# A change to a kernel

A Trainium2 kernel in raw Bass. Each change is traced through the code before it is run; then its result is given, and at the end why.

## The inputs

The reference program's inputs, by name, type and shape:

~~~text
L0_attn_u: float32 [8, 512, 512]
L0_attn_in_proj_w: float32 [2368, 512]
L0_attn_conv_w: float32 [1280, 4]
L0_attn_conv_b: float32 [1280]
L0_attn_dt_bias: float32 [64]
L0_attn_A_log: float32 [64]
L0_attn_D: float32 [64]
L0_attn_norm_weight: float32 [1024]
L0_attn_out_proj_w: float32 [512, 1024]
L0_ffn_gate_up_packed: int32 [2816, 64]
L0_ffn_gate_up_scales: float16 [4, 2816]
L0_ffn_down_packed: int32 [512, 176]
L0_ffn_down_scales: float16 [11, 512]
~~~

## The kernel

This version passes the check below. Parts that the changes do not touch are left out, as marked.

~~~python
from contextlib import ExitStack
import numpy as np
import concourse.bass as bass
from concourse import mybir
ALU = mybir.AluOpType
ACT = mybir.ActivationFunctionType
AX = mybir.AxisListType
F32 = mybir.dt.float32
F16 = mybir.dt.float16
BF16 = mybir.dt.bfloat16
I32 = mybir.dt.int32
U16 = mybir.dt.uint16
RMAX = bass.bass_isa.ReduceOp.max
P = 128
NB = 8
L = 512
DM = 512
KT = DM // P
DI = 1024
CT = DI // P
NH = 64
HD = DI // NH
NS = 128
NP = NH // 2
CH = 64
NC = L // CH
NG = 4
LH = L // 2
SLOTS = NC * NG
TT = L // P
TAPS = 4
IN_COLS = NH + 2 * NS + 2 * DI
FI = 1408
# ... lines 34 to 40 stand in the diff
SPLIT_SLOT = {k + 1: (k,) for k in range(KT)}
DEC = 352
NEG = -1.0e30
LOG1P = [2.0 / (2 * k + 1) for k in range(8)]
HEAD = ["a0", "z1", "z2", "e0", "a1", "e1", "z3", "a2", "a3", "e2", "z4", "z5", "z6", "z7"]
TAIL = {"pro": ["x7", "z0"] + HEAD, "body": ["x7", "z0", "o3", "q3"] + HEAD, "last": ["o3", "q3"]}
# ... lines 47 to 51 left out
CONV_TILES = ["B", "C"] + [f"x{i}" for i in range(CT)]
# ... lines 53 to 55 left out
def need(eng, sem, value):
    if isinstance(value, int) and value <= 0:
        return
    eng.wait_ge(sem, value)
def banks_of(uses):
    return [i % 2 for i in range(len(uses))]
class Stage:
    def __init__(self, kind, b):
        self.kind = kind
        self.scan = b if kind != "pro" else None
        self.proj = {"pro": 0, "body": b + 1, "last": None}[kind]
        uses = {"pro": PRO_USES, "body": BODY_USES, "last": LAST_USES}
        uses = {k: u + [(SLOTS, name) for name in TAIL[k] if name[0] not in "ae" and name != "q3"] for k, u in uses.items()}
        self.uses, self.tail = uses[kind], TAIL[kind]
        pro, body = [[banks_of(uses[k]).count(i) for i in range(2)] for k in ("pro", "body")]
        self.base = [0, 0] if kind == "pro" else [b * body[i] + pro[i] for i in range(2)]
    def bank(self, name):
        at = [u for _, u in self.uses].index(name)
        banks = banks_of(self.uses)
        count = self.base[banks[at]] + banks[:at].count(banks[at])
        return banks[at], count, count + 1
    def at(self, slot):
        return [u for s, u in self.uses if s == slot]
    def before(self):
        return Stage("pro", 0) if isinstance(self.scan, int) and self.scan == 0 else Stage("body", self.scan - 1)
    def last_z(self):
        found = [self.bank(f"z{i}") for i in (CT - 2, CT - 1)]
        assert found[0][0] != found[1][0]
        return [(bk, full) for bk, _, full in found]
class Chain:
    def __init__(self, eng, sem, per, b):
        self.eng, self.sem, self.per, self.base, self.k = eng, sem, per, b * per, 0
    def step(self, ins, then=None):
        self.k += 1
        ins.then_inc(self.sem, 1)
        self.eng.wait_ge(self.sem, self.base + self.k)
        if then:
            then(self.eng)
    def end(self):
        assert self.k == self.per, (self.k, self.per)
def build(nc, u_t, u_tok, w_in_t, conv_w, conv_b, dt_bias, a_log, d_skip, norm_w, w_out_t,
          gu_words, gu_scales, dn_words, dn_scales, all_scales, c_sel, c_rhs, c_lhs, c_dec, c_ident, c_mask,
          c_shift, out, nb=NB):
    ctx = ExitStack()
    with ctx:
        def sem(name):
            return ctx.enter_context(nc.semaphore(name))
        cs_dram = nc.dram_tensor("cs_dram", [nb, 3 * NH, L], BF16, kind="Internal")
        ld_dram = nc.dram_tensor("ld_dram", [nb, 3, NP, 2, L], BF16, kind="Internal")
        x1_dram = nc.dram_tensor("x1_dram", [nb * L, DM], F32, kind="Internal")
        gu_dram = nc.dram_tensor("gu_dram", [2, KT, P, 2 * FI], F16, kind="Internal")
        dn_dram = nc.dram_tensor("dn_dram", [2, P, FT, DM], F16, kind="Internal")
# ... lines 108 to 114 left out
        ident = keep("ident", [P, P])
        half = keep("half", [P, 1])
        w_in_scale, w_in_undo = scal[:, 0:1], scal[:, 1:2]
        gu_in_scale, dn_in_scale = scal[:, 2:3], scal[:, 3:4]
        gate_undo, up_undo, down_undo = scal[:, 4:5], scal[:, 5:6], scal[:, 6:7]
        scratch1 = scal[:, 7:8]
        p1 = ExitStack()
        def sb(name, shape, dt=F32):
# ... lines 123 to 136 stand in the diff
        decay = sb("decay", [P, NG, CT, CH])
        mix = sb("mix", [P, NG, CT, CH])
        xpad = sb("xpad", [P, 2, NP, 2 * HD])
        xend = sb("xend", [P, NP, 2 * HD])
        state = sb("state", [P, DI])
# ... lines 142 to 145 left out
        yoff = sb("yoff", [P, CT, CH])
        y = sb("y", [P, 2, CT, CH])
        sq = sb("sq", [P, CT, CH])
# ... lines 149 to 162 stand in the diff
        cw = sb("cw", [P, 2 + CT, TAPS])
        cws = sb("cws", [P, 2 + CT, TAPS])
        cb = sb("cb", [P, 2 + CT])
        dskip = sb("dskip", [P, CT])
        normw = sb("normw", [P, CT])
        dtbias = sb("dtbias", [NH, 1])
        aneg = sb("aneg", [P, 1])
# ... lines 170 to 174 left out
        utmp = sb("utmp", [P, 2])
        msv = sb("msv", [P, TT])
        rinv = sb("rinv", [P, TT])
# ... lines 178 to 184 stand in the diff
        fw_scale = sb("fw_scale", [P, 2, DEC], F16)
        fw_mag = sb("fw_mag", [P, DEC], I32)
        fw_sign = sb("fw_sign", [P, DEC], I32)
        fw_w = sb("fw_w", [P, DEC])
# ... lines 189 to 196 stand in the diff
        gu_hi = sb2("gu_hi", [P, KT, 2 * FI], F16)
        gu_lo = sb2("gu_lo", [P, KT, 2 * FI], F16)
        dn_hi = sb2("dn_hi", [P, FT, DM], F16)
        dn_lo = sb2("dn_lo", [P, FT, DM], F16)
        xa = sb2("xa", [P, TT, DM])
        xt_hi = sb2("xt_hi", [P, KT, L], F16)
        xt_lo = sb2("xt_lo", [P, KT, L], F16)
# ... lines 204 to 216 left out
        p2.close()
        def bank(name):
            return ctx.enter_context(nc.psum_tensor(name, [P, 512], F32))
# ... lines 220 to 228 stand in the diff
        csp_in = sem("csp_in")
        parts_out = sem("parts_out")
        x1_out = [sem("x1_out0"), sem("x1_out1")]
        fw_in = [sem("fw_in0"), sem("fw_in1")]
        fw_out = [sem("fw_out0"), sem("fw_out1")]
        fw_chain = sem("fw_chain")
        fw_done = sem("fw_done")
        pro_dve = sem("pro_dve")
        pro_act = sem("pro_act")
        pro_pool = sem("pro_pool")
        u_max = sem("u_max")
# ... lines 240 to 243 left out
        in_full = [sem("in_full0"), sem("in_full1")]
        q3_full = sem("q3_full")
        q3_free = sem("q3_free")
        in_free = [sem("in_free0"), sem("in_free1")]
        tap3 = sem("tap3")
        conv_chain = sem("conv_chain")
        silu_done = sem("silu_done")
        dt_act = sem("dt_act")
        dt_dve = sem("dt_dve")
        t_full = sem("t_full")
        t_free = sem("t_free")
        d_full = sem("d_full")
        e_done = sem("e_done")
# ... lines 257 to 261 left out
        s_add = sem("s_add")
# ... lines 263 to 266 left out
        y_done = sem("y_done")
# ... lines 268 to 274 left out
        gw_in = sem("gw_in")
        xa_in = sem("xa_in")
        xr_in = [sem("xr_in0"), sem("xr_in1")]
        tr_full = sem("tr_full")
        xh_done = sem("xh_done")
        xl_done = sem("xl_done")
        g_full = sem("g_full")
        up_full = sem("up_full")
# ... lines 283 to 288 left out
        ms_done = sem("ms_done")
        ri_done = sem("ri_done")
        o_chain = sem("o_chain")
# ... lines 292 to 305 stand in the diff
        @block.sync
        def _(sp):
# ... lines 308 to 317 left out
            def store_parts(b):
                sp.wait_ge(dt_dve, (b + 1) * DT_STEPS)
                settled(sp)
                for half_ in range(2):
                    t, row = slice(half_ * LH, (half_ + 1) * LH), half_ * NH
                    sp.dma_start(cs_dram[b].rearrange("(r q) t -> q r t", r=3)[:, :, t], cs_parts[row:row + NH, :, :])\
                      .then_inc(parts_out, 16)
# ... lines 325 to 351 left out
            def load_fw(b, k):
                kind, i = fw_units[k]
# ... lines 354 to 356 left out
                if kind == "g":
                    cols = bass.ds(b * SLICE_G, DEC)
                    loads = (words, gu_words[:, cols]), (scales, gu_scales[:, cols])
                else:
                    cols = bass.ds(b * SLICE_D + i * (SLICE_D // 2), SLICE_D // 2)
                    loads = [(dst.rearrange("p (g n) -> p g n", g=FT), src[:, :, cols])
                             for dst, src in ((words, dn_words), (scales, dn_scales))]
                for dst, src in loads:
                    sp.dma_start(dst, src).then_inc(fw_in[k % 2], 16)
            def store_fw(b, k):
                kind, i = fw_units[k]
                sp.wait_ge(fw_done, b * 6 + k + 1)
                settled(sp)
                for part, w in enumerate((fw_hi, fw_lo)):
                    if kind == "g":
                        sp.dma_start(gu_dram[part, i][:, bass.ds(b * SLICE_G, DEC)], w[:, k % 2, :]).then_inc(fw_out[k % 2], 16)
                    else:
                        cols = bass.ds(b * SLICE_D + i * (SLICE_D // 2), SLICE_D // 2)
                        sp.dma_start(dn_dram[part][:, :, cols], w[:, k % 2, :].rearrange("p (g n) -> p g n", g=FT)).then_inc(fw_out[k % 2], 16)
# ... lines 376 to 378 left out
                store_fw(b, k)
            def load_head(b):
# ... lines 381 to 386 stand in the diff
                load_res(b, 1)
                load_fw(b, 0)
                load_fw(b, 1)
                for n in range(SLOTS):
# ... lines 391 to 396 stand in the diff
                        store_parts(b + 1)
                    if n == 30 and st.proj is not None:
                        load_head(b + 1)
                    for k, part in DECODE_AT[st.kind].get(n, []):
                        if part == 3:
                            next_fw(b, k)
                    for tt in range(2):
                        if f"o{tt}" in st.at(n):
                            store_x1(b, tt)
                            load_res(b, tt + 2)
                    if "o2" in st.at(n):
                        store_x1(b, 2)
# ... lines 409 to 428 stand in the diff
            load_head(0)
            body(Stage("body", 0))
            with sp.Fori(1, nb - 1) as i:
# ... lines 432 to 448 stand in the diff
                sp.dma_start(xr[:, tt % 2, :], x1_dram[bass.ds(f * L + tt * P, P), :]).then_inc(xr_in[tt % 2], 16)
            def ffn(f, last):
# ... lines 451 to 454 left out
                for tt in range(TT):
                    sp.wait_ge(o_done, f * TT + tt + 1)
                    settled(sp)
                    sp.dma_start(out[bass.ds(f * L + tt * P, P), :], xr[:, tt % 2, :]).then_inc(out_out[tt % 2], 16)
# ... lines 459 to 464 left out
            for k in range(2):
                sp.wait_ge(out_out[k], nb * 32)
        @block.tensor
        def _(pe):
            mm, tr = nc.tensor.matmul, nc.tensor.transpose
            def project(st, name):
                bk, free, _ = st.bank(name)
# ... lines 472 to 477 stand in the diff
                for k in range(KT):
                    for j, (w, u) in enumerate(passes):
                        last = mm(ps_in[bk][0:m, :], w[:, k, col:col + m], u[:, k, :],
                                  start=(k == 0 and j == 0), stop=(k == KT - 1 and j == 2))
                last.then_inc(in_full[bk], 1)
            def square_sum(st, tt):
                pe.wait_ge(sum_chain, (st.scan * NC + 2 * tt + 2) * 3)
                if tt == TT - 1:
                    pe.wait_ge(y1_done, (st.scan + 1) * 7)
                    mm(ps_yo[:, 0:1], ssum[:, tt * P:(tt + 1) * P], ones[:, :], start=True, stop=True).then_inc(q3_full, 1)
                    return
                bk, free, _ = st.bank(f"q{tt}")
                need(pe, in_free[bk], free)
                mm(ps_in[bk][:, 0:1], ssum[:, tt * P:(tt + 1) * P], ones[:, :], start=True, stop=True)\
                    .then_inc(in_full[bk], 1)
            def out_proj(st, tt):
                bk, free, _ = st.bank(f"o{tt}")
                pe.wait_ge(gate_done, st.scan * NC + 2 * tt + 2)
# ... lines 496 to 550 left out
            def from_before(b, c):
                pe.wait_ge(s_add, b * 14 + 2 * c)
# ... lines 553 to 557 left out
            def new_state(b, c):
                pe.wait_ge(xe_done, b * SLOTS + NG * c + NG)
                need(pe, s_add, b * 14 + 2 * c)
                need(pe, y1_done, b * 7 + c)
                if c == 0:
                    need(pe, q3_free, b)
                for h2, to in enumerate((ps_s, ps_yo)):
# ... lines 565 to 570 stand in the diff
                    c, g = n // NG, n % NG
                    if n + 3 < SLOTS:
                        exponents(b, n + 3)
                    if c + 1 < NC:
# ... lines 575 to 578 left out
                    within(b, n)
                    if g == 1 and c > 0:
# ... lines 581 to 586 stand in the diff
                    elif name[0] == "e":
# ... lines 588 to 610 stand in the diff
                for m in range(FT):
                    for off, banks, full, used in ((0, ps_g, g_full, sg_done), (FI, ps_u, up_full, hf_done)):
                        need(pe, used, f * FT + m - 1)
                        col = off + m * P
                        for k in range(KT):
                            for j, (w, x) in enumerate(((gu_hi, xt_hi), (gu_hi, xt_lo), (gu_lo, xt_hi))):
# ... lines 617 to 624 stand in the diff
                        if tt == 0:
                            pe.wait_ge(hh_done, f * FT + k + 1)
                            pe.wait_ge(hl_done, f * FT + k + 1)
                        for j, (h, w) in enumerate(((h_hi, dn_hi), (h_hi, dn_lo), (h_lo, dn_hi))):
                            last = mm(ps_n[tt % 2][:, :], h[:, k, t], w[:, k, :],
                                      start=(k == 0 and j == 0), stop=(k == FT - 1 and j == 2))
# ... lines 631 to 641 stand in the diff
            ffn(nb - 1, True)
        @block.scalar
        def _(act):
            ac = nc.scalar.activation
            def split_hi(b, before, tiles):
                act.wait_ge(u_scale, (b + 1) * 5)
                if before is not None:
                    for bk, count in before.last_z():
                        act.wait_ge(in_full[bk], count)
                for k in tiles:
                    ac(u_hi[:, k, :], u32[:, k, :], ACT.Identity, scale=uscale[:, 0:1]).then_inc(u_hi_done, 1)
            def take_dt(st):
                bk, _, full = st.bank("dt")
                act.wait_ge(in_full[bk], full)
# ... lines 656 to 659 left out
                last.then_inc(in_free[bk], 1)
# ... lines 661 to 663 left out
            def ln_dt(b):
                act.wait_ge(dt_dve, b * DT_STEPS + 15)
                ac(dtc[:, :], dta[:, :], ACT.Ln).then_inc(dt_act, 1)
            def take_conv(st, name):
                m = CONV_TILES.index(name)
                bk, _, full = st.bank(name)
                act.wait_ge(in_full[bk], full)
# ... lines 671 to 673 left out
            def silu_all(st):
                b = st.proj
                bk, _, count = st.bank(CONV_TILES[-1])
                act.wait_ge(in_free[bk], count)
                need(act, t_full, b * 32)
                need(act, yo_full, b * 7)
                need(act, xd_done, b * NC)
                ac(bc[:, :, :], pre[:, 0:2, :], ACT.Silu).then_inc(silu_done, 1)
                for h in range(2):
                    ac(xs[:, 4 * h:4 * h + 4, :], pre[:, 2 + 4 * h:6 + 4 * h, :], ACT.Silu).then_inc(silu_done, 1)
# ... lines 684 to 689 stand in the diff
                    act.wait_ge(sq_done, (st.scan + 1) * NC)
                ac(zg[:, int(name[1]), :], ps_in[bk][:, :], ACT.Silu, scale=uundo[:, 0:1]).then_inc(in_free[bk], 1)
            def use_in(st, slot):
                for name in st.at(slot):
# ... lines 694 to 697 left out
            def aux(b, c, at):
                use = AUX_ORDER[at]
                act.wait_ge(t_full, b * 32 + c * 4 + at + 1)
                if use < 2:
# ... lines 702 to 704 left out
                    for h2 in range(2):
                        rows = slice(h2 * CH, (h2 + 1) * CH)
                        src = ps_t[0:CH, :].rearrange("p (q h d) -> p q h d", h=2, d=HD)[:, :, h2, :]
# ... lines 708 to 724 left out
            def exp_group(b, n):
# ... lines 726 to 728 left out
                ac(decay[:, n % NG, :, :].rearrange("p a b -> p (a b)"), ps_d[n % 2][:, :], ACT.Exp).then_inc(e_done, 1)
            def body(st):
                b = st.scan
                for n in range(SLOTS):
# ... lines 733 to 742 left out
                    if st.proj is not None and n == 7:
                        exp_dt(st.proj)
# ... lines 745 to 752 stand in the diff
                    order.remove("z3")
                    order.insert(order.index("z4"), "z3")
                for name in order:
                    if name in CONV_TILES:
                        take_conv(st, name)
                        if st.kind == "body":
                            square(st.scan, NC - 1)
                        silu_all(st)
                    elif name[0] == "a":
                        aux(st.proj, 0, int(name[1]))
                    elif name[0] == "e":
# ... lines 764 to 796 stand in the diff
                        act.wait_ge(g_full, f * FT + m + 1)
                        need(act, hf_done, f * FT + m - 1)
                        ac(sg[:, m % 2, :], ps_g[m % 2][:, :], ACT.Silu, scale=gate_undo).then_inc(sg_done, 1)
                    if m >= 1:
                        act.wait_ge(hf_done, f * FT + m)
# ... lines 802 to 809 stand in the diff
                    ac(junk[:, :], ps_n[tt % 2][:, :], ACT.Square, scale=down_undo,
                       accum_out=ss2[:, tt % 2:tt % 2 + 1]).then_inc(ss_done, 1)
# ... lines 812 to 820 stand in the diff
            ffn(nb - 1, True)
        @block.vector
        def _(dve):
            v = nc.vector
            def measure_u(b):
                dve.wait_ge(u_in, (b + 1) * 16)
                need(dve, u_all, b)
                v.tensor_reduce(umax[:, :], u32[:, :, :], AX.XY, ALU.max, apply_absolute_value=True).then_inc(u_max, 1)
            def scale_u(b, before):
                ch = Chain(dve, u_scale, 5, b)
                dve.wait_ge(u_all, b + 1)
                if before is not None:
                    for bk, count in before.last_z():
                        dve.wait_ge(in_free[bk], count)
# ... lines 835 to 847 left out
            def taps(st, name):
                m = CONV_TILES.index(name)
                bk, _, _ = st.bank(name)
                at = st.proj * 20 + 2 * m
# ... lines 852 to 864 left out
            def dt_second(b, part):
                ch = Chain(dve, dt_dve, DT_STEPS, b)
                ch.k = DT_PART[part]
                if part == 0:
                    dve.wait_ge(dt_act, b * 2 + 1)
                    ch.step(v.tensor_scalar(dtc[:, :], dtb[:, :], 2.0, None, ALU.add))
                    ch.step(v.reciprocal(dtd[:, :], dtc[:, :]))
                elif part == 1:
                    ch.step(v.tensor_tensor(dtb[:, :], dtb[:, :], dtd[:, :], ALU.mult))
                    ch.step(v.tensor_tensor(dtc[:, :], dtb[:, :], dtb[:, :], ALU.mult))
                    ch.step(v.tensor_scalar(dtd[:, :], dtc[:, :], LOG1P[7], LOG1P[6], ALU.mult, ALU.add))
                    ch.step(v.tensor_tensor(dtd[:, :], dtd[:, :], dtc[:, :], ALU.mult))
                elif part == 2:
                    for k in range(5, 0, -1):
                        ch.step(v.scalar_tensor_tensor(dtd[:, :], dtd[:, :], LOG1P[k], dtc[:, :], ALU.add, ALU.mult))
                elif part == 3:
                    ch.step(v.scalar_tensor_tensor(dtd[:, :], dtd[:, :], LOG1P[0], dtb[:, :], ALU.add, ALU.mult))
                    ch.step(v.scalar_tensor_tensor(dtd[:, :], dta[:, :], 0.0, dtd[:, :], ALU.max, ALU.add))
                    ch.step(v.tensor_scalar(dta[:, :], dtd[:, :], 1e-18, None, ALU.max))
                    ch.step(v.tensor_scalar(dtb[:, :], dtd[:, :], aneg[:, 0:1], None, ALU.mult))
                else:
                    ch.step(v.tensor_tensor_scan(dte[:, :], mask[:, :], dtb[:, :], 0.0, ALU.mult, ALU.add))
                    need(dve, parts_out, b * 96)
                    ch.step(v.tensor_copy(cs_parts[:, 0, :], dte[:, :]))
                    ch.step(v.tensor_tensor(dtf[:, :], dte[:, :], cs_parts[:, 0, :], ALU.subtract))
                    ch.step(v.tensor_copy(cs_parts[:, 1, :], dtf[:, :]))
                    v.tensor_tensor(cs_parts[:, 2, :], dtf[:, :], cs_parts[:, 1, :], ALU.subtract)
                assert part == 4 or ch.k == DT_PART[part + 1]
            def dt_third(b):
                ch = Chain(dve, dt_dve, DT_STEPS, b)
                ch.k = 20
                dve.wait_ge(dt_act, b * 2 + 2)
                ch.step(v.tensor_tensor(dtc[:, :], dtc[:, :], dte[:, :], ALU.subtract))
                ch.step(v.tensor_copy(ld_parts[:, 0, :], dtc[:, :]))
                ch.step(v.tensor_tensor(dtf[:, :], dtc[:, :], ld_parts[:, 0, :], ALU.subtract))
                ch.step(v.tensor_copy(ld_parts[:, 1, :], dtf[:, :]))
                ch.step(v.tensor_tensor(ld_parts[:, 2, :], dtf[:, :], ld_parts[:, 1, :], ALU.subtract))
                ch.end()
# ... lines 903 to 963 left out
            def mean_square(st, tt):
                if tt == TT - 1:
                    full, count, free, src = q3_full, st.scan + 1, q3_free, ps_yo
                else:
                    bk, _, count = st.bank(f"q{tt}")
                    full, free, src = in_full[bk], in_free[bk], ps_in[bk]
# ... lines 970 to 972 left out
            def norm_tile(st, tt):
                b = st.scan
                bk, _, full = st.bank(f"o{tt}")
# ... lines 976 to 981 left out
                v.scalar_tensor_tensor(res[:, i, :], ps_in[bk][:, :], rinv[:, tt:tt + 1], res[:, i, :],
                                       ALU.mult, ALU.add).then_inc(in_free[bk], 1)
                dve.wait_ge(in_free[bk], full)
# ... lines 985 to 987 left out
            def norm_tile_end(st, tt):
                b, i = st.scan, tt % 2
                dve.wait_ge(rstd_done, b * TT + tt + 1)
                v.tensor_scalar(res[:, i, :], res[:, i, :], mv[:, i, 0:1], rstd[:, i:i + 1],
                                ALU.subtract, ALU.mult).then_inc(x1_done, 1)
            def use_in(st, slot):
                for name in st.at(slot):
# ... lines 995 to 997 left out
                        mean_square(st, int(name[1]))
                    elif name[0] == "o":
# ... lines 1000 to 1005 stand in the diff
                mixing(b, 1)
                for n in range(SLOTS):
                    c, g = n // NG, n % NG
                    if n == 0 and st.proj is not None:
                        scale_u(st.proj, st.before())
# ... lines 1011 to 1026 left out
                    if st.proj is not None:
                        if n == 6:
                            dt_first(st)
                        if n in DT_SLOT:
                            dt_second(st.proj, DT_SLOT[n])
                        if n == 23:
                            dt_third(st.proj)
                    for k, part in DECODE_AT[st.kind].get(n, []):
                        decode(b, k, part)
# ... lines 1036 to 1041 stand in the diff
                norm_tile_end(st, TT - 1)
# ... lines 1043 to 1056 stand in the diff
            assert ch.k == MAXES_READY
            dve.wait_ge(pro_pool, 2)
            ch.step(v.tensor_scalar(maxes[:, :], maxes_all[:, :], 1e-30, None, ALU.max))
# ... lines 1060 to 1066 left out
            v.tensor_scalar(up_undo, inv2[:, 1:2], 2.0 ** -31, None, ALU.mult)
            ch.step(v.tensor_scalar(scratch1, pow2[:, 1:2], pow2[:, 1:2], 0.5, ALU.mult, ALU.mult))
            assert ch.k == W_SCALED
# ... lines 1070 to 1104 stand in the diff
                    dve.wait_ge(sg_done, f * FT + m + 1)
                    need(dve, hh_done, f * FT + m - 1)
# ... lines 1107 to 1114 stand in the diff
                    dve.wait_ge(ss_done, f * TT + tt + 1)
                    v.tensor_scalar(ms2[:, i:i + 1], ss2[:, i:i + 1], 1.0 / DM, 1e-6, ALU.mult, ALU.add).then_inc(ms_done, 1)
                    dve.wait_ge(ri_done, f * TT + tt + 1)
                    ch.step(v.tensor_scalar(rk2[:, i:i + 1], ri2[:, i:i + 1], down_undo, None, ALU.mult))
                    dve.wait_ge(xr_in[i], f * 32 + 16 * (tt // 2) + 16)
                    ch.step(v.scalar_tensor_tensor(xr[:, i, :], ps_n[i][:, :], rk2[:, i:i + 1], xr[:, i, :],
                                                   ALU.mult, ALU.add))
                    ch.step(v.bn_stats(bn2[:, i, :], xr[:, i, :]), settled)
                    ch.step(v.bn_aggr(mv2[:, i, :], bn2[:, i, :]))
                    v.tensor_scalar(mv2[:, i, 1:2], mv2[:, i, 1:2], 1e-5, None, ALU.add).then_inc(o_chain, 1)
                    dve.wait_ge(rs_done, f * TT + tt + 1)
                    v.tensor_scalar(xr[:, i, :], xr[:, i, :], mv2[:, i, 0:1], rs2[:, i:i + 1],
                                    ALU.subtract, ALU.mult).then_inc(o_done, 1)
# ... lines 1128 to 1136 stand in the diff
            ffn(nb - 1, True)
        @block.gpsimd
        def _(pool):
            g_ = nc.gpsimd
            def reduce_u(b):
                pool.wait_ge(u_max, b + 1)
# ... lines 1143 to 1145 left out
            def to_end(b, n):
                c, g = n // NG, n % NG
                pool.wait_ge(e_done, b * SLOTS + n + 1)
                pool.wait_ge(t_free, b * 32 + c * 4 + 3)
# ... lines 1150 to 1268 left out
    zs, xb, ds = w_in[:DI], w_in[DI:2 * DI + 2 * NS], w_in[2 * DI + 2 * NS:]
# ... lines 1270 to 1272 left out
    sel = np.zeros((2, NH, CT, P), np.float32)
# ... lines 1274 to 1287 left out
    mask = np.broadcast_to(np.arange(LH) % CH != 0, (P, LH))
# ... lines 1289 to 1296 left out
        "a_log": c(np.tile(a_log[heads], 2)[:, None]),
# ... lines 1298 to 1313 left out
~~~

## The check

Each version is built for the chip and then run in the instruction-level simulator with its race detector on. The run must end, and the outputs must be finite and agree with the reference within bounds. A version can fail by a data race, a semaphore race, a deadlock, NaN or inf, wrong values, a read of memory that it has not written, or a refusal by the build. The simulator fills memory that was never written with NaN and refuses most reads of bytes that still belong to an earlier tile.

## Change 1, to the kernel above

~~~diff
--- before.py
+++ after.py
@@ -34,7 +34,10 @@
 FT = FI // P
 GU_SCALES = KT * 2 * FI // P
 ALL_SCALES = GU_SCALES + FT * DM // P
-MAXES_READY, W_SCALED, PRO_DVE, PRO_ACT = 2, 6, 7, 1 + KT
+MAXES_READY, W_SCALED = 2, 6
+XB_COLS = NH + 2 * NS + DI
+W_BLOCKS = [(0, NH + 2 * NS)] + [(NH + 2 * NS + i * 4 * P, 4 * P) for i in range(2 * DI // (4 * P))]
+W_NEEDED = {"dt": 1, "x0": 2, "x4": 3, "z0": 4, "z4": 5}
 DT_STEPS = 25
 DT_PART = [1, 3, 7, 12, 16]
 DT_SLOT = {9: 0, 11: 1, 13: 2, 17: 3, 19: 4}
@@ -123,14 +126,22 @@
             return p1.enter_context(nc.sbuf_tensor(name, shape, dt))
         w_hi = sb("w_hi", [P, KT, IN_COLS], F16)
         w_lo = sb("w_lo", [P, KT, IN_COLS], F16)
+        pre = sb("pre", [P, 2 + CT, L])
+        u32 = sb("u32", [P, KT, L])
+        u_hi = sb("u_hi", [P, KT, L], F16)
+        u_lo = sb("u_lo", [P, KT, L], F16)
+        dta = sb("dta", [P, LH])
+        dtb = sb("dtb", [P, LH])
+        dtc = sb("dtc", [P, LH])
+        dtd = sb("dtd", [P, LH])
+        dte = sb("dte", [P, LH])
+        dtf = sb("dtf", [P, LH])
+        cs_parts = sb("cs_parts", [P, 3, LH], BF16)
+        ld_parts = sb("ld_parts", [P, 3, LH], BF16)
         w_out = sb("w_out", [P, CT, DM])
-        pre = sb("pre", [P, 2 + CT, L])
         bc = sb("bc", [P, 2, L])
         xs = sb("xs", [P, CT, L])
         zg = sb("zg", [P, CT, L])
-        u32 = sb("u32", [P, KT, L])
-        u_hi = sb("u_hi", [P, KT, L], F16)
-        u_lo = sb("u_lo", [P, KT, L], F16)
         res = sb("res", [P, 2, DM])
         rhs_d = sb("rhs_d", [P, 2, NP, CH], BF16)
         lhs_d = sb("lhs_d", [P, 2, NG, 2 * CH], BF16)
@@ -149,14 +160,6 @@
         ssum = sb("ssum", [P, L])
         cs12 = sb("cs12", [P, L], BF16)
         cs3 = sb("cs3", [NH, L], BF16)
-        cs_parts = sb("cs_parts", [P, 3, LH], BF16)
-        ld_parts = sb("ld_parts", [P, 3, LH], BF16)
-        dta = sb("dta", [P, LH])
-        dtb = sb("dtb", [P, LH])
-        dtc = sb("dtc", [P, LH])
-        dtd = sb("dtd", [P, LH])
-        dte = sb("dte", [P, LH])
-        dtf = sb("dtf", [P, LH])
         sel = sb("sel", [P, CT, P], BF16)
         sel_dec = sb("sel_dec", [6, 2, P], BF16)
         mask = sb("mask", [P, LH], BF16)
@@ -178,7 +181,7 @@
         bn = sb("bn", [P, 2, 6])
         mv = sb("mv", [P, 2, 2])
         rstd = sb("rstd", [P, 2])
-        wmax = sb("wmax", [P, KT])
+        wmax = sb("wmax", [P, 2 * KT])
         scales_once = sb("scales_once", [P, ALL_SCALES], F16)
         shift = sb("shift", [P, 2], I32)
         fw_words = sb("fw_words", [P, 2, DEC], I32)
@@ -189,8 +192,12 @@
         fw_hi = sb("fw_hi", [P, 2, DEC], F16)
         fw_lo = sb("fw_lo", [P, 2, DEC], F16)
         p1.close()
-        rooms = [(pre, 0), (pre, IN_COLS), (zg, 0), (xs, 0)]
-        w_src = [t[:, :, :].rearrange("p a b -> p (a b)")[:, at:at + IN_COLS] for t, at in rooms]
+        rooms = [(xs, k * XB_COLS) for k in range(KT - 1)] + [(pre, (CT - 1) * L)]
+        w_xb, w_z = [[t[:, :, :].rearrange("p a b -> p (a b)")[:, at:at + n] for t, at in rooms_]
+                     for n, rooms_ in ((XB_COLS, rooms), (DI, [(zg, k * DI) for k in range(KT)]))]
+        assert (KT - 1) * XB_COLS <= CT * L and XB_COLS <= 3 * L
+        def w_src(k, col, n):
+            return w_xb[k][:, col:col + n] if col < XB_COLS else w_z[k][:, col - XB_COLS:col - XB_COLS + n]
         p2 = ExitStack()
         def sb2(name, shape, dt=F32):
             return p2.enter_context(nc.sbuf_tensor(name, shape, dt))
@@ -220,9 +227,15 @@
         ps_in = [bank("ps_in0"), bank("ps_in1")]
         ps_d = [bank("ps_d0"), bank("ps_d1")]
         ps_t, ps_s, ps_yd, ps_yo = bank("ps_t"), bank("ps_s"), bank("ps_yd"), bank("ps_yo")
+        small_in = sem("small_in")
         const_in = sem("const_in")
         passed = sem("passed")
-        w_in_in = sem("w_in_in")
+        w_xb_in = sem("w_xb_in")
+        w_z_in = [sem(f"w_z_in{k}") for k in range(KT)]
+        w_out_in = sem("w_out_in")
+        w_out_done = sem("w_out_done")
+        w_hi_done = sem("w_hi_done")
+        w_lo_done = sem("w_lo_done")
         u_in = sem("u_in")
         res_in = [sem("res_in0"), sem("res_in1")]
         rq_in = [sem("rq_in0"), sem("rq_in1")]
@@ -292,14 +305,16 @@
         rs_done = sem("rs_done")
         o_done = sem("o_done")
         out_out = [sem("out_out0"), sem("out_out1")]
-        N_CONST = 16 * 17
+        W_STEPS = 2 * KT + 2
+        N_GW = 16 * (W_STEPS + 4)
+        N_SMALL, N_CONST = 16 * 5, 16 * 11
         SLICE_G, SLICE_D = 2 * FI // NB, DM // NB
         assert SLICE_G == DEC and FT * SLICE_D == 2 * DEC
         fw_units = [("g", i) for i in range(KT)] + [("d", i) for i in range(2)]
         DECODE_AT = {"body": {21: [(0, 0), (0, 1)], 25: [(0, 2), (0, 3)], 27: [(1, 0), (1, 1)], 29: [(1, 2), (1, 3)]},
                      "last": {n: [(n // 4, n % 4)] for n in range(24)}}
         DECODE_LATE = {"body": [2, 3, 4, 5], "last": []}
-        ps_g, ps_u, ps_t2, ps_n = ps_in, ps_d, [ps_t, ps_s], [ps_yd, ps_yo]
+        ps_g, ps_u, ps_t2, ps_n = ps_d, ps_in, [ps_t, ps_s], [ps_yd, ps_yo]
         block = ctx.enter_context(nc.Block())
         def settled(eng):
             eng.sem_inc(passed, 1)
@@ -381,6 +396,46 @@
                 load_cs(b)
                 load_rows(b, 0)
                 load_rows(b, 1)
+            def room_free(last):
+                for bk, full in last.before().last_z():
+                    sp.wait_ge(in_full[bk], full)
+                sp.wait_ge(silu_done, nb * 3)
+                sp.wait_ge(u_max, nb + 1)
+                sp.wait_ge(parts_out, nb * 96)
+            def load_weights(step):
+                if step < 2 * KT:
+                    part, k = divmod(step, KT)
+                    cols = slice(0, SLICE_G * (nb - 1))
+                    sp.dma_start((gu_hi, gu_lo)[part][:, k, cols], gu_dram[part, k][:, cols]).then_inc(gw_in, 16)
+                else:
+                    part, cols = step - 2 * KT, slice(0, SLICE_D * (nb - 1))
+                    sp.dma_start((dn_hi, dn_lo)[part][:, :, cols], dn_dram[part][:, :, cols]).then_inc(gw_in, 16)
+            def load_last_slices():
+                for part in range(2):
+                    cols = slice(SLICE_G * (nb - 1), SLICE_G * nb)
+                    sp.dma_start((gu_hi, gu_lo)[part][:, :, cols], gu_dram[part].rearrange("k p n -> p k n")[:, :, cols])\
+                      .then_inc(gw_in, 16)
+                    cols = slice(SLICE_D * (nb - 1), SLICE_D * nb)
+                    sp.dma_start((dn_hi, dn_lo)[part][:, :, cols], dn_dram[part][:, :, cols]).then_inc(gw_in, 16)
+            def load_xa(f):
+                need(sp, tr_full, f * KT)
+                settled(sp)
+                sp.dma_start(xa[:, :, :], x1_dram[bass.ds(f * L, L), :].rearrange("(t p) n -> p t n", p=P)).then_inc(xa_in, 16)
+            def ahead(st, n):
+                if n == 2:
+                    room_free(st)
+                    for k in range(2):
+                        sp.wait_ge(fw_out[k], (nb - 1) * 3 * 32)
+                if 2 <= n < 2 + W_STEPS:
+                    load_weights(n - 2)
+                if n == 2 + W_STEPS:
+                    for k in range(2):
+                        sp.wait_ge(x1_out[k], 32)
+                    load_xa(0)
+                if n == 26:
+                    for k in range(2):
+                        sp.wait_ge(fw_out[k], nb * 3 * 32)
+                    load_last_slices()
             def body(st):
                 b = st.scan
                 load_res(b, 0)
@@ -391,6 +446,8 @@
                     c = n // NG + 2
                     if n == 8 and st.proj is not None:
                         load_u(b + 2, True)
+                    if st.kind == "last":
+                        ahead(st, n)
                     if n % NG == 1 and c < NC:
                         load_rows(b, c)
                     if n == 25 and st.proj is not None:
@@ -409,20 +466,24 @@
                 store_x1(b, 3)
                 for k in DECODE_LATE[st.kind]:
                     next_fw(b, k)
+            for k in range(KT):
+                sp.dma_start(w_xb[k], w_in_t[k * P:(k + 1) * P, 0:XB_COLS]).then_inc(w_xb_in, 16)
             load_u(0, False)
+            small = [(scales_once[:, :], all_scales), (cw[:, :, :], conv_w), (cb[:, :], conv_b),
+                     (dtbias[:, :], dt_bias), (aneg[:, :], a_log)]
+            later = [(dskip[:, :], d_skip), (normw[:, :], norm_w), (sel[:, :, :], c_sel),
+                     (sel_dec[:, :, :], c_dec), (ident[:, :], c_ident), (mask[:, :], c_mask), (shift[:, :], c_shift)]
+            later += [(rhs_d[6:94, i, :, :], c_rhs) for i in range(2)]
+            later += [(lhs_d[:94, i, :, :], c_lhs) for i in range(2)]
+            for dst, src in small:
+                sp.dma_start(dst, src).then_inc(small_in, 16)
             for k in range(KT):
-                sp.dma_start(w_src[k], w_in_t[k * P:(k + 1) * P, :]).then_inc(w_in_in, 16)
-            consts = [(cw[:, :, :], conv_w), (cb[:, :], conv_b), (dtbias[:, :], dt_bias), (aneg[:, :], a_log),
-                      (dskip[:, :], d_skip), (normw[:, :], norm_w), (sel[:, :, :], c_sel),
-                      (sel_dec[:, :, :], c_dec), (ident[:, :], c_ident), (mask[:, :], c_mask), (shift[:, :], c_shift),
-                      (w_out[:, :, :], w_out_t.rearrange("(k p) n -> p k n", p=P))]
-            consts += [(rhs_d[6:94, i, :, :], c_rhs) for i in range(2)]
-            consts += [(lhs_d[:94, i, :, :], c_lhs) for i in range(2)]
-            for dst, src in consts:
+                sp.dma_start(w_z[k], w_in_t[k * P:(k + 1) * P, XB_COLS:IN_COLS]).then_inc(w_z_in[k], 16)
+            for dst, src in later:
                 if src.dtype == U16:
                     src = src.bitcast(BF16)
                 sp.dma_start(dst, src).then_inc(const_in, 16)
-            sp.dma_start(scales_once[:, :], all_scales).then_inc(const_in, 16)
+            sp.dma_start(w_out[:, :, :], w_out_t.rearrange("(k p) n -> p k n", p=P)).then_inc(w_out_in, 16)
             load_u(1, True)
             sp.wait_ge(const_in, N_CONST)
             store_parts(0)
@@ -432,17 +493,7 @@
                 body(Stage("body", i))
             body(Stage("last", nb - 1))
             for k in range(2):
-                sp.wait_ge(fw_out[k], nb * 3 * 32)
                 sp.wait_ge(x1_out[k], nb * 32)
-            for part, w in enumerate((gu_hi, gu_lo)):
-                sp.dma_start(w[:, :, :], gu_dram[part].rearrange("k p n -> p k n")).then_inc(gw_in, 16)
-            def load_xa(f):
-                need(sp, tr_full, f * KT)
-                settled(sp)
-                sp.dma_start(xa[:, :, :], x1_dram[bass.ds(f * L, L), :].rearrange("(t p) n -> p t n", p=P)).then_inc(xa_in, 16)
-            load_xa(0)
-            for part, w in enumerate((dn_hi, dn_lo)):
-                sp.dma_start(w[:, :, :], dn_dram[part]).then_inc(gw_in, 16)
             def load_xr(f, tt):
                 need(sp, out_out[tt % 2], f * 32 + 16 * (tt // 2))
                 settled(sp)
@@ -472,6 +523,9 @@
                 if name == "dt":
                     pe.wait_ge(u_hi_done, (st.proj + 1) * KT)
                     pe.wait_ge(u_lo_done, (st.proj + 1) * KT)
+                if st.kind == "pro" and name in W_NEEDED:
+                    pe.wait_ge(w_hi_done, KT * W_NEEDED[name])
+                    pe.wait_ge(w_lo_done, KT * W_NEEDED[name])
                 need(pe, in_free[bk], free)
                 col, m = IN_COL[name], (NH if name == "dt" else P)
                 passes = [(w_hi, u_hi), (w_hi, u_lo), (w_lo, u_hi)]
@@ -565,6 +619,13 @@
                     rows = slice(h2 * CH, (h2 + 1) * CH)
                     mm(to[:, :].rearrange("p (q d) -> p q d", d=HD), gb[rows, c % 2, CH:CH + NS], xend[rows, :, h2 * HD:(h2 + 1) * HD],
                        start=True, stop=True).then_inc(s_full, 1)
+            def turn(f, tiles):
+                pe.wait_ge(xa_in, 16 * (f + 1))
+                for i in tiles:
+                    need(pe, xl_done, f * KT + i - 1)
+                    for t in range(TT):
+                        last = tr(ps_t2[i % 2][:, t * P:(t + 1) * P], xa[:, t, i:DM:KT], ident[:, :])
+                    last.then_inc(tr_full, 1)
             def body(st):
                 b = st.scan
                 for n in range(SLOTS):
@@ -581,6 +642,10 @@
                         from_before(b, c)
                 tail(st)
             def tail(st):
+                if st.kind == "last":
+                    pe.wait_ge(t_free, nb * 32)
+                    pe.wait_ge(s_add, nb * 14)
+                    turn(0, range(KT))
                 for name in st.tail:
                     if name[0] == "a":
                         aux(st.proj, 0, int(name[1]))
@@ -588,23 +653,15 @@
                         exponents(st.proj, int(name[1]))
                     else:
                         use(st, name)
-            pe.wait_ge(const_in, N_CONST)
-            pe.wait_ge(pro_dve, PRO_DVE)
-            pe.wait_ge(pro_act, PRO_ACT)
             pro = Stage("pro", 0)
             use_in(pro, 0)
+            pe.wait_ge(const_in, N_CONST)
             tail(pro)
+            pe.wait_ge(w_out_done, 1)
             body(Stage("body", 0))
             with pe.Fori(1, nb - 1) as i:
                 body(Stage("body", i))
             body(Stage("last", nb - 1))
-            def turn(f):
-                pe.wait_ge(xa_in, 16 * (f + 1))
-                for i in range(KT):
-                    need(pe, xl_done, f * KT + i - 1)
-                    for t in range(TT):
-                        last = tr(ps_t2[i % 2][:, t * P:(t + 1) * P], xa[:, t, i:DM:KT], ident[:, :])
-                    last.then_inc(tr_full, 1)
             def gate_up(f):
                 pe.wait_ge(xh_done, (f + 1) * KT)
                 pe.wait_ge(xl_done, (f + 1) * KT)
@@ -617,8 +674,13 @@
                                 last = mm(banks[m % 2][:, :], w[:, k, col:col + P], x[:, k, :],
                                           start=(k == 0 and j == 0), stop=(k == KT - 1 and j == 2))
                         last.then_inc(full, 1)
-            def down(f):
+            def turn_next(f, last, tiles):
+                if not last:
+                    turn(f + 1, tiles)
+            def down(f, last):
                 for tt in range(TT):
+                    if tt == 1:
+                        turn_next(f, last, (2, 3))
                     need(pe, o_chain, (f * TT + tt - 1) * 5 - 3)
                     t = slice(tt * P, (tt + 1) * P)
                     for k in range(FT):
@@ -631,11 +693,16 @@
                     last.then_inc(dn_full, 1)
             def ffn(f, last):
                 gate_up(f)
-                if not last:
-                    turn(f + 1)
-                down(f)
-            turn(0)
-            pe.wait_ge(gw_in, 64)
+                turn_next(f, last, (0, 1))
+                down(f, last)
+            end = Stage("last", nb - 1)
+            pe.wait_ge(e_done, nb * SLOTS)
+            for name in ("o2", "o3"):
+                bk, _, full = end.bank(name)
+                pe.wait_ge(in_free[bk], full)
+            pe.wait_ge(y_done, nb * NC)
+            pe.wait_ge(q3_free, nb)
+            pe.wait_ge(gw_in, N_GW)
             ffn(0, False)
             with pe.Fori(1, nb - 1) as f:
                 ffn(f, False)
@@ -684,6 +751,8 @@
             def take_z(st, name):
                 bk, _, full = st.bank(name)
                 act.wait_ge(in_full[bk], full)
+                if st.kind == "pro" and name == "z0":
+                    act.wait_ge(w_lo_done, KT * len(W_BLOCKS))
                 if st.kind == "body" and name == "z0":
                     ob, _, ofull = st.bank("o3")
                     act.wait_ge(in_full[ob], ofull)
@@ -745,8 +814,16 @@
                     if st.proj is not None and n == 20:
                         ln_dt(st.proj)
                 tail(st)
+            def turn(f, tiles):
+                for i in tiles:
+                    act.wait_ge(tr_full, f * KT + i + 1)
+                    if i == 0:
+                        need(act, up_full, f * FT)
+                    ac(xt_hi[:, i, :], ps_t2[i % 2][:, :], ACT.Copy, scale=1024.0).then_inc(xh_done, 1)
             def tail(st):
                 if st.kind == "last":
+                    act.wait_ge(dt_dve, nb * DT_STEPS)
+                    turn(0, range(KT))
                     square(st.scan, NC - 1)
                 order = list(st.tail)
                 if "z3" in order:
@@ -764,33 +841,37 @@
                         exp_group(st.proj, int(name[1]))
                     elif name[0] == "z":
                         take_z(st, name)
-            act.wait_ge(const_in, N_CONST)
-            act.wait_ge(pro_pool, 1)
+            def weights_hi(block):
+                col, n = W_BLOCKS[block]
+                for k in range(KT):
+                    ac(w_hi[:, k, col:col + n], w_src(k, col, n), ACT.Identity, scale=w_in_scale).then_inc(w_hi_done, 1)
+            act.wait_ge(small_in, N_SMALL)
             ac(aneg[:, :], aneg[:, :], ACT.Exp).then_inc(pro_act, 1)
             act.wait_ge(pro_dve, W_SCALED)
-            for k in range(KT):
-                ac(w_hi[:, k, :], w_src[k], ACT.Identity, scale=w_in_scale).then_inc(pro_act, 1)
+            weights_hi(0)
             split_hi(0, None, range(KT))
+            weights_hi(1)
             pro = Stage("pro", 0)
             take_dt(pro)
             exp_dt(0)
-            act.wait_ge(pro_dve, PRO_DVE)
             take_conv(pro, "B")
             take_conv(pro, "C")
-            ln_dt(0)
+            weights_hi(2)
             for i in range(CT - 1):
+                if i == 5:
+                    act.wait_ge(w_lo_done, KT * 3)
                 take_conv(pro, f"x{i}")
+                if i == 2:
+                    ln_dt(0)
+                if i in (3, 5):
+                    weights_hi(i // 2 + 2)
+            act.wait_ge(const_in, N_CONST)
+            act.wait_ge(pro_pool, 1)
             tail(pro)
             body(Stage("body", 0))
             with act.Fori(1, nb - 1) as i:
                 body(Stage("body", i))
             body(Stage("last", nb - 1))
-            def turn(f):
-                for i in range(KT):
-                    act.wait_ge(tr_full, f * KT + i + 1)
-                    if i == 0:
-                        need(act, up_full, f * FT)
-                    ac(xt_hi[:, i, :], ps_t2[i % 2][:, :], ACT.Copy, scale=1024.0).then_inc(xh_done, 1)
             def hidden(f):
                 for m in range(FT + 1):
                     if m < FT:
@@ -802,8 +883,10 @@
                         if m == 1:
                             need(act, dn_full, f * TT)
                         ac(h_hi[:, m - 1, :], hf[:, (m - 1) % 2, :], ACT.Copy).then_inc(hh_done, 1)
-            def squares(f):
+            def squares(f, last):
                 for tt in range(TT):
+                    if tt == 1 and not last:
+                        turn(f + 1, (2, 3))
                     act.wait_ge(dn_full, f * TT + tt + 1)
                     need(act, ms_done, f * TT + tt - 1)
                     need(act, ss_done, f * TT + tt)
@@ -812,9 +895,10 @@
             def ffn(f, last):
                 hidden(f)
                 if not last:
-                    turn(f + 1)
-                squares(f)
-            turn(0)
+                    turn(f + 1, (0, 1))
+                squares(f, last)
+            for k in range(2):
+                act.wait_ge(x1_out[k], nb * 32)
             ffn(0, False)
             with act.Fori(1, nb - 1) as f:
                 ffn(f, False)
@@ -1000,6 +1084,11 @@
                         if int(name[1]) == TT - 1:
                             mean_square(st, TT - 1)
                         norm_tile(st, int(name[1]))
+            def turn(f, tiles):
+                for i in tiles:
+                    dve.wait_ge(xh_done, f * KT + i + 1)
+                    v.scalar_tensor_tensor(xt_lo[:, i, :], ps_t2[i % 2][:, :], 1024.0, xt_hi[:, i, :],
+                                           ALU.mult, ALU.subtract).then_inc(xl_done, 1)
             def body(st):
                 b = st.scan
                 mixing(b, 0)
@@ -1036,6 +1125,9 @@
                 y_all(b, NC - 1)
                 norm_tile_end(st, TT - 2)
                 use_in(st, SLOTS - 1)
+                if st.kind == "last":
+                    dve.wait_ge(parts_out, nb * 96)
+                    turn(0, range(KT))
                 use_in(st, SLOTS)
                 if st.proj is not None:
                     measure_u(b + 2)
@@ -1043,14 +1135,17 @@
                 for k in DECODE_LATE[st.kind]:
                     for part in range(4):
                         decode(b, k, part)
-            ch = Chain(dve, pro_dve, PRO_DVE, 0)
+            ch = Chain(dve, pro_dve, W_SCALED, 0)
             v.memset(ones[:, :], 1.0)
             v.memset(half[:, :], -0.5)
-            dve.wait_ge(const_in, N_CONST)
+            dve.wait_ge(w_xb_in, KT * 16)
+            for k in range(KT):
+                v.tensor_reduce(wmax[:, k:k + 1], w_xb[k], AX.X, ALU.max, apply_absolute_value=True)
             measure_u(0)
-            dve.wait_ge(w_in_in, KT * 16)
-            for j, src in enumerate(w_src):
-                v.tensor_reduce(wmax[:, j:j + 1], src, AX.X, ALU.max, apply_absolute_value=True)
+            for k in range(KT):
+                dve.wait_ge(w_z_in[k], 16)
+                v.tensor_reduce(wmax[:, KT + k:KT + k + 1], w_z[k], AX.X, ALU.max, apply_absolute_value=True)
+            dve.wait_ge(small_in, N_SMALL)
             v.tensor_reduce(maxes[:, 1:2], scales_once[:, 0:GU_SCALES], AX.X, ALU.max)
             ch.step(v.tensor_reduce(maxes[:, 2:3], scales_once[:, GU_SCALES:ALL_SCALES], AX.X, ALU.max))
             ch.step(v.tensor_reduce(maxes[:, 0:1], wmax[:, :], AX.X, ALU.max))
@@ -1070,35 +1165,42 @@
             v.tensor_scalar(down_undo, scratch1, pow2[:, 2:3], None, ALU.mult)
             dve.wait_ge(pro_act, 1)
             v.tensor_scalar(aneg[:, :], aneg[:, :], -1.0, None, ALU.mult)
-            for k in range(CT):
-                v.tensor_scalar(w_out[:, k, :], w_out[:, k, :], normw[:, k:k + 1], None, ALU.mult)
-            for k in range(KT):
-                dve.wait_ge(pro_act, 2 + k)
-                ins = v.scalar_tensor_tensor(w_lo[:, k, :], w_src[k], w_in_scale, w_hi[:, k, :],
-                                             ALU.mult, ALU.subtract)
-            ch.step(ins)
-            ch.end()
+            assert ch.k == W_SCALED
+            def weights_lo(block):
+                col, n = W_BLOCKS[block]
+                for k in range(KT):
+                    dve.wait_ge(w_hi_done, KT * block + k + 1)
+                    v.scalar_tensor_tensor(w_lo[:, k, col:col + n], w_src(k, col, n), w_in_scale,
+                                           w_hi[:, k, col:col + n], ALU.mult, ALU.subtract).then_inc(w_lo_done, 1)
             scale_u(0, None)
+            weights_lo(0)
             split_lo(0, range(KT))
+            weights_lo(1)
             pro = Stage("pro", 0)
             dt_first(pro)
-            for part in range(len(DT_PART)):
-                dt_second(0, part)
             taps(pro, "B")
+            dt_second(0, 0)
             taps(pro, "C")
-            dt_third(0)
+            dve.wait_ge(const_in, N_CONST)
+            dt_second(0, 1)
+            weights_lo(2)
             for i in range(CT):
+                if i < 3:
+                    dt_second(0, 2 + i)
+                if i == 3:
+                    dt_third(0)
                 taps(pro, f"x{i}")
+                if i in (3, 5):
+                    weights_lo(i // 2 + 2)
             measure_u(1)
+            dve.wait_ge(w_out_in, 16)
+            for k in range(CT):
+                last = v.tensor_scalar(w_out[:, k, :], w_out[:, k, :], normw[:, k:k + 1], None, ALU.mult)
+            last.then_inc(w_out_done, 1)
             body(Stage("body", 0))
             with dve.Fori(1, nb - 1) as i:
                 body(Stage("body", i))
             body(Stage("last", nb - 1))
-            def turn(f):
-                for i in range(KT):
-                    dve.wait_ge(xh_done, f * KT + i + 1)
-                    v.scalar_tensor_tensor(xt_lo[:, i, :], ps_t2[i % 2][:, :], 1024.0, xt_hi[:, i, :],
-                                           ALU.mult, ALU.subtract).then_inc(xl_done, 1)
             def hidden(f):
                 for m in range(FT):
                     dve.wait_ge(up_full, f * FT + m + 1)
@@ -1107,8 +1209,10 @@
                     need(dve, hl_done, f * FT + m - 1)
                     v.scalar_tensor_tensor(hf[:, m % 2, :], ps_u[m % 2][:, :], up_undo, sg[:, m % 2, :],
                                            ALU.mult, ALU.mult).then_inc(hf_done, 1)
-            def norms(f):
+            def norms(f, last):
                 for tt in range(TT):
+                    if tt == 1 and not last:
+                        turn(f + 1, (2, 3))
                     i = tt % 2
                     ch = Chain(dve, o_chain, 20, f)
                     ch.k = 5 * tt
@@ -1128,9 +1232,8 @@
             def ffn(f, last):
                 hidden(f)
                 if not last:
-                    turn(f + 1)
-                norms(f)
-            turn(0)
+                    turn(f + 1, (0, 1))
+                norms(f, last)
             ffn(0, False)
             with dve.Fori(1, nb - 1) as f:
                 ffn(f, False)
~~~

### Trace

1. Hunks in order.
   - Constants: `MAXES_READY, W_SCALED`, `XB_COLS`, `W_BLOCKS`, `W_NEEDED`.
   - SBUF: `pre`, `u32`, `u_hi`, `u_lo`, the `dt*` buffers and the parts buffers move in front of `w_out`; `wmax` doubles; weight staging is re-cut over `xs`, `pre`, `zg`.
   - Semaphores: `small_in`, `w_xb_in`, `w_z_in`, `w_out_in`, `w_out_done`, `w_hi_done`, `w_lo_done`. Counts `N_GW`, `N_SMALL`, `N_CONST`. `ps_g` and `ps_u` swap banks.
   - SP: `room_free`, `load_weights`, `load_last_slices`, and `load_xa(0)` inside the last scan stage; split startup loads; old final loads removed.
   - PE, ACT, DVE: weights scaled by block, startup interleaved, `turn(0)` placed in the last tail, later turns split (0,1) and (2,3); PE gets PSUM waits before the FFN; ACT waits on `x1_out`.

2. Startup counts. `small` has 5 loads and `N_SMALL` is 80. `later` has 7 + 2 + 2 = 11, and `N_CONST` is 176. Four `w_xb_in` loads give 64, the awaited `KT * 16`; each `w_z_in[k]` has one load and its own wait. `assert ch.k == MAXES_READY` sees two steps and W_SCALED is 6. `N_GW` is 16·(10+4) = 224: ten steps plus two parts times two slice loads. All agree.

3. Staging rooms. `XB_COLS` = 64+256+1024 = 1344. Three rooms take 4032 of the 4096 columns of `xs`; the fourth starts at 3584 in `pre` and ends at 4928 of 5120, over tiles x5 to x7. Could ACT write x5 before DVE has read the room? `if i == 5: act.wait_ge(w_lo_done, KT * 3)` asks for 12, which is blocks 0 to 2, the whole XB part. DVE incremented each one after waiting for `w_hi_done`. `xs` is overwritten later still, in `silu_all`. `zg` is filled exactly by 4·1024; `take_z` for z0 waits for 20, all five blocks. Closed.

4. Does PE read unscaled weights? Blocks start at 0, 320, 832, 1344 and 1856. dt, B, C need block 0, x0–x3 block 1, x4–x7 block 2, z0–z3 block 3, z4–z7 block 4, given the dt, B/C, x, z layout that `XB_COLS` implies. `W_NEEDED` requires 1, 2, 3, 4, 5 blocks at the first of each. The `IN_COL` table is left out.

5. Does the interleaved startup lock? ACT runs hi(0), split, hi(1), dt, B, C, hi(2), x0, x1, x2, `ln_dt(0)`, x3, hi(3), and so on. DVE runs lo(0), split, lo(1), `dt_first`, B, part 0, C, part 1, lo(2), part 2, x0, part 3, x1, part 4, x2, `dt_third`. `ln_dt` wants `dt_dve` 15, reached in part 3 before DVE's x1. `dt_third` wants `dt_act` 2, given after ACT's x2, which needs only PE and a bank freed by x0. x5 on ACT waits for lo(2), long past. No cycle. The mask is read in part 4, after DVE's `const_in` wait.

6. Removed `pro_act`/`pro_dve` waits of PE and ACT: PE now has the block counts, and `w_out_done` guards `w_out` before the first body. DVE reads `normw` after `const_in` and `w_out` after `w_out_in`. `ones` reaches PE behind `sum_chain`, far downstream of DVE's chains. ACT's early work precedes `pro_pool` 1 explicitly, but its `pro_dve` wait lies behind DVE's wait for `pro_pool` 2.

7. Aliases, from the shared base. Phase 1 ends: `w_hi` 18944, `w_lo` 37888, `pre` 58368, `u32` 66560, `u_hi` 70656, `u_lo` 74752, six dt buffers 80896, parts 82432 and 83968. With FT = 11, phase 2 ends: `gu_hi` 22528, `gu_lo` 45056, `dn_hi` 56320, `dn_lo` 67584, `xa` 75776, `xt_hi` 79872, `xt_lo` 83968. The early set ends exactly before `w_out`, which the last stage still reads.

8. Are the covered buffers dead at slot 2 of the last stage? `last.before()` is body 6, projecting block 7. Its last z `in_full` values close `w_hi`, `w_lo`, `u_hi`, `u_lo`, and the splits' reads of `u32` too. `silu_done` 24 closes `pre`, `u_max` 9 closes the final `measure_u(8)` and its load. `parts_out` 768 closes the parts and, through `dt_dve`, `dta`. ACT waits for `dt_dve` 200 before writing `xt_hi` over dtb–dte; DVE waits for `parts_out` before `xt_lo` over `dtf` and the parts. Closed as far as the printed accesses show.

9. DRAM order. `fw_out[k]` gains 96 per block. At n = 2 no block-7 store has been issued, so the wait for 7·96 names exactly the earlier slices. Loads take columns 0:2464 of gu and 0:448 of dn; block-7 stores touch 2464:2816 and 448:512. Stores go out at n = 3, 7, ..., 23, and n = 26 waits for 768 before loading them. `load_xa(0)` reads block 0 after `x1_out` 32 on both slots, met stages earlier.

10. Last tail: can `turn(0)` block? PE waits for `t_free` 256 and `s_add` 112, so `ps_t` and `ps_s` are free. Tiles 0 and 1 go out; tile 2 needs `xl_done` 1. ACT copies before `square(…, NC - 1)`, and DVE must reach its turn through `y_all(b, 7)`, `norm_tile_end` of tile 2, and `use_in(31)`. Tile 2 needs chunks up to 5 only (`2 * tt + 2` = 6), not the square of chunk 7. Tile 3's work comes after the turn on all three engines. No cycle appears; the slot table is left out.

11. PSUM at the FFN. `ps_g` is `ps_d`: `e_done` 256 covers it. `ps_u` is `ps_in`: the o2 and o3 `in_free` waits cover two successive bank uses. `ps_yd` has `y_done`, and `ps_yo` has also `q3_free`. The Trainium skill's PSUM page says that two engines on one bank and quadrant at once raise a collision, so these waits matter; none is missing. DVE's `hf` follows `sg_done`.

12. Split turns. For f+1, i = 0 needs `xl_done` 4(f+1)−1, i.e. the previous tile 2 in the same bank, and i = 1 needs 4(f+1). ACT's i = 0 waits for `up_full` (f+1)·FT, so the old `xt` is finished. Tiles 2 and 3 follow down tile 0 on PE, square 0 on ACT, and norm 0 on DVE; none needs down tile 1. `gate_up(f+1)` waits for all four. First, middle and sixth blocks count alike, and `last` skips them.

13. `wmax` itself grows by 16 bytes a partition. Weighing: the riskiest access is `load_weights` over the phase 1 buffers during the last scan, closed by `room_free`. Hidden uses in the last stage are the residual doubt; the forecast is a pass.

Verdict before the run: it passes the check (chance of passing: 81 in 100).

### Result

The version deadlocked.

~~~text
DeadlockException: Deadlock detected!
simulate(): machine quiescent with 52 timeline(s) still parked — deadlock:
  core 0 I-10884: parked on SemWait { wait: SyncWait { sync_type: semaphore, id: 183, ant_name: Some("ms_done"), wait_mode: sem_ge_imm, wait_value: Some(2), wait_reg: None }, receive_overhead_ns: 35 }
  core 0 I-4709: parked on SemWait { wait: SyncWait { sync_type: semaphore, id: 185, ant_name: Some("o_chain"), wait_mode: sem_ge_imm, wait_value: Some(7), wait_reg: None }, receive_overhead_ns: 29 }
[cut]
~~~

## Trying a fix

The message is cut. Its `o_chain` 7 is PE's wait in `down(0, False)` at `tt = 3`: (3-1)·5-3 = 7. The `ms_done` 2 waiter is likely in left-out Pool code, since ACT's printed wait for 2 stands behind `dn_full` 4. DVE never reaches tile 1's `ms_done`. The change gave PE's `down` a parameter `last`, but its inner `last = mm(...)` rebinds that name during tile 0. At `tt == 1`, `turn_next(f, last, (2, 3))` therefore receives a matmul instruction, `not last` is false, and the transposes are skipped. ACT waits for `tr_full` 7, which stays at 6; DVE waits for `xh_done` 7. A repair must keep the flag intact; renaming the matmul result does so. ACT's `squares` and DVE's `norms` never rebind theirs.

~~~diff
--- before.py
+++ after.py
@@ -689,7 +689,7 @@
                             pe.wait_ge(hl_done, f * FT + k + 1)
                         for j, (h, w) in enumerate(((h_hi, dn_hi), (h_hi, dn_lo), (h_lo, dn_hi))):
-                            last = mm(ps_n[tt % 2][:, :], h[:, k, t], w[:, k, :],
+                            done = mm(ps_n[tt % 2][:, :], h[:, k, t], w[:, k, :],
                                       start=(k == 0 and j == 0), stop=(k == FT - 1 and j == 2))
-                    last.then_inc(dn_full, 1)
+                    done.then_inc(dn_full, 1)
             def ffn(f, last):
                 gate_up(f)
~~~

PE now issues tiles 2 and 3 between down tiles 0 and 1, so `tr_full` gains four per block and ACT and DVE move on. Tile 2 needs `xl_done` 5 and tile 3 needs 6, both given before DVE's norm 0, so no new cycle forms. No space or count changes. The scan stages already ran through; the remaining risk is a wrong value or race in the later FFN blocks, which the deadlock hid. Chance of passing: 88 in 100.

The patched version passed the check.

The pass confirms that keeping the flag under its own name lets PE emit the transposes of tiles 2 and 3; the patched version was not run on a chip. The patch cures the fault, adds no wait beyond those that `turn` already carries and gives up nothing. The forecast's "`tr_full` gains four per block" does not hold for the last FFN block, which adds none. That Pool waits for `ms_done` 2 stays a guess at left-out lines.

## Why change 1 failed

The deciding rule is Python name binding in the code: a parameter and an assignment in one function share one name, and `if not last:` is evaluated while the program is generated. Before the change, `down(f)` took no flag, and `turn(f + 1)` stood in `ffn`, where nothing rebinds `last`. The missing instructions are absent from the program itself, so a chip would hang too (not run); the Trainium skill's "Debugging Trainium Hangs" lists unsatisfiable semaphore waits as a cause.

The trace in hindsight. Step 12 is false where it says "Tiles 2 and 3 follow down tile 0 on PE". It took the flag to be intact on the loop's second trip. Evaluating `if not last:` there would have given False. Step 12's "`gate_up(f+1)` waits for all four" therefore rests on increments that never come, and its "First, middle and sixth blocks count alike" counted the consumers' waits without counting PE's increments.

The call with (0, 1) is sound because it stands in `ffn`, where `last` is not reassigned; `gate_up` has its own local `last`. Step 13 placed the main risk in `load_weights`, not in this loop. In the patched version the flag reaches `turn_next` unchanged, and step 12's order on PE holds.

To carry over. When a Python flag is passed into a function that generates instructions, check whether that function assigns anything else to the name before a test of the flag, an earlier trip of a loop included. Then count the increments actually emitted against the other engines' waits.
